# A change to a kernel

A Trainium2 kernel in raw Bass. Each change is traced through the code before it is run; then its result is given, and at the end why.

## The inputs

From the reference program:

~~~python
kernel_name = 'mk_gnn_preln_d2_gnn_r8_c24c81'
~~~

The reference program's inputs, by name, type and shape:

~~~text
x: float32 [12500, 16]
src: int32 [400000]
dst: int32 [400000]
edge_weight: float32 [400000]
L0_gnn_W1: float32 [64, 32]
L0_gnn_b1: float32 [64]
L0_gnn_W2: float32 [16, 64]
L0_gnn_b2: float32 [16]
L1_gnn_w0: float32 [16, 128]
L1_gnn_b0: float32 [128]
L1_gnn_w1: float32 [128, 128]
L1_gnn_b1: float32 [128]
L1_gnn_w2: float32 [128, 128]
L1_gnn_b2: float32 [128]
L1_gnn_w3: float32 [128, 16]
L1_gnn_b3: float32 [16]
~~~

## The kernel

This version passes the check below. Parts that the changes do not touch are left out, as marked.

~~~python
from contextlib import ExitStack
import numpy as np
import concourse.bass as bass
from concourse import mybir
F32 = mybir.dt.float32
I32 = mybir.dt.int32
I16 = mybir.dt.int16
BF16 = mybir.dt.bfloat16
ALU = mybir.AluOpType
ACT = mybir.ActivationFunctionType
AX = mybir.AxisListType
P = 128
U = 8
BE = U * P
# ... lines 15 to 21 stand in the diff
    HID = w1.shape[0]
    NW = -(-N // P)
    NP = NW * P
    PADN = NP - 1
    LASTN = N - (NW - 1) * P
    NT = -(-E // (2 * BE)) * 2 * U
    NB = NT // U
# ... lines 29 to 36 left out
    with ExitStack() as ctx:
        def sb(name, shape, dt=F32):
            return ctx.enter_context(nc.sbuf_tensor(name, shape, dt))
        def sem(name):
            return ctx.enter_context(nc.semaphore(name))
        def dram(name, shape, dt=F32):
            return nc.dram_tensor(name, shape, dt, kind="Internal").ap()
# ... lines 44 to 46 left out
        tab_sheaf = dram("tab_sheaf", (NP, DT))
        tab_gcn = [dram("tab_gcn0", (NP, D)), dram("tab_gcn1", (NP, HID)),
# ... lines 49 to 58 stand in the diff
        srcI = sb("srcI", [P, CT], I32)
        big = sb("big", [P, NP])
        agg = sb("agg", [P, NW, D + 1])
# ... lines 62 to 72 stand in the diff
        rcnt = sb("rcnt", [1, 3, NBR])
        bmm = sb("bmm", [P, 2, 4])
        w1T = sb("w1T", [2 * D, P])
        w2T = sb("w2T", [P, 2 * D])
        wn1 = sb("wn1", [P, 2 * D])
        wn2 = sb("wn2", [D, P])
        b1c = sb("b1c", [P, 1])
        b2r = sb("b2r", [P, 2 * D])
# ... lines 81 to 127 stand in the diff
        nat_in = sem("nat_in")
        nat_f = sem("nat_f")
# ... lines 130 to 139 left out
        hist_end = sem("hist_end")
# ... lines 141 to 146 left out
        tab_out = [sem(f"tab_out{p}") for p in range(5)]
        ix_ready = [sem(f"ix_ready{p}") for p in range(5)]
# ... lines 149 to 154 stand in the diff
        rows_done = sem("rows_done")
        xt_ready = sem("xt_ready")
        xT_done = sem("xT_done")
        xT_copied = sem("xT_copied")
        hid_done = sem("hid_done")
        hid_copied = sem("hid_copied")
        uv_done = sem("uv_done")
        msg_ready = sem("msg_ready")
        sum_done = sem("sum_done")
        sum_copied = sem("sum_copied")
        pool_steps = sem("pool_steps")
        pe_steps = sem("pe_steps")
        dve_steps = sem("dve_steps")
# ... lines 168 to 186 left out
        def gview(p, h):
            flat = g[:, h].rearrange("p u f -> p (u f)")
            return flat[:, 0:U * GF[p]].rearrange("p (u f) -> p u f", f=GF[p])
        def window_sums(p):
            return wide if AF[p] == HID else agg[:, :, 0:AF[p]]
        def visits(eng, b):
            first = eng.value_load(rng[0:1, bass.ds(b, 1), 0:1], min_val=0, max_val=NB * NW - 1)
            end = eng.value_load(rng[0:1, bass.ds(b, 1), 1:2], min_val=1, max_val=NB * NW)
            shift = eng.value_load(rng[0:1, bass.ds(b, 1), 2:3], min_val=-NB * NW, max_val=NW - 1)
            return first, end, shift
        def window(w):
            return nc.s_assert_within(w, 0, NW - 1, skip_runtime_bounds_check_because=(
                "a body's visits go from the window of its least dst to that of its greatest"))
        def roots(act, k):
            v = (st[:, 1, :], st[:, 2, :], st[:, 2, :], st[:, 1, :])[k]
            act.wait_ge(need_root, k + 1)
            act.activation(v, v, ACT.Sqrt).then_inc(root_done, 1)
# ... lines 204 to 209 stand in the diff
                to = to.rearrange("t (c p) -> t c p", p=P)
                sp.dma_start(to[:, 0:FC, :], t[0:FC * P * P].rearrange("(c t p) -> t c p", c=FC, p=P)).then_inc(nat_in, 16)
                sp.dma_start(to[0:LASTT, FC, :], t[FC * P * P:E].rearrange("(t p) -> t p", p=P)).then_inc(nat_in, 16)
            sp.dma_start(xin[:, 0:NW - 1, :], rows(x[0:(NW - 1) * P], D)).then_inc(x_in, 16)
            sp.dma_start(xin[0:LASTN, NW - 1, :], x[(NW - 1) * P:N]).then_inc(x_in, 16)
            sp.dma_start(wn1[0:H0, 0:2 * D], W1).then_inc(wt_in, 16)
            sp.dma_start(wn1[H0:P, 0:D], W1[:, D:2 * D]).then_inc(wt_in, 16)
            sp.dma_start(wn1[H0:P, D:2 * D], W1[:, 0:D]).then_inc(wt_in, 16)
            sp.dma_start(wn2[:, 0:H0], W2).then_inc(wt_in, 16)
            sp.dma_start(wn2[:, H0:P], W2).then_inc(wt_in, 16)
            sp.dma_start(b1c[0:H0, :], b1.rearrange("(h o) -> h o", o=1)).then_inc(consts_dma, 16)
            sp.dma_start(b1c[H0:P, :], b1.rearrange("(h o) -> h o", o=1)).then_inc(consts_dma, 16)
            sp.dma_start(b2r[:, 0:D], b2.partition_broadcast(P)).then_inc(consts_dma, 16)
            sp.dma_start(b2r[:, D:2 * D], b2.partition_broadcast(P)).then_inc(consts_dma, 16)
# ... lines 224 to 227 left out
            sp.dma_start(c3r[:], c3.partition_broadcast(P)).then_inc(consts_dma, 16)
            sp.wait_ge(nat_f, 1)
            for a, t in ((0, src_flat), (1, dst_flat)):
                sp.dma_start(t.rearrange("(c t p) -> t c p", c=CH, p=P),
                             nat[a].rearrange("t (c p) -> t c p", p=P)).then_inc(flat_out, 16)
            sp.wait_ge(flat_out, 32)
            sp.wait_ge(turned_out, 3 * -(-CH // 4))
            sp.dma_start(bodies, dst_flat.rearrange("(r e) -> r e", e=4 * BE)).then_inc(bodies_in, 16)
# ... lines 236 to 240 left out
            sp.dma_start(rows(tab_sheaf, DT), hn[:]).then_inc(tab_out[0], 16)
            def row_loads(b, h):
                for to, t in ((drow[h], dst_flat), (srow[h], src_flat)):
# ... lines 244 to 258 stand in the diff
            for p in range(1, 5):
                sp.wait_ge(tab_ready[p], 1)
                sp.dma_start(rows(tables[p], GF[p]), window_sums(p)).then_inc(tab_out[p], 16)
            sp.wait_ge(y_ready, 1)
            sp.dma_start(rows(out[0:(NW - 1) * P], D), y[:, 0:NW - 1, :]).then_inc(stored, 16)
            sp.dma_start(out[(NW - 1) * P:N], y[0:LASTN, NW - 1, :]).then_inc(stored, 16)
# ... lines 265 to 282 stand in the diff
                                            bass.IndirectOffsetOnAxis(ap=ix[:, h, u:u + 1], axis=0)
                                            ).then_inc(gathered[p][h], 16)
            pool.wait_ge(zeroed, 1)
            for q in range(Q):
# ... lines 287 to 301 stand in the diff
                        pool.sem_inc(pool_steps, 1)
                        pool.indirect_dma_start(acc_src[u % Q],
# ... lines 304 to 309 stand in the diff
                    for h in range(2):
                        b = 2 * i + h
                        pool.wait_ge(ix_ready[p], b + 1)
                        pool.sem_inc(pool_steps, 1)
# ... lines 314 to 322 stand in the diff
                if k >= 2:
# ... lines 324 to 395 stand in the diff
                        for j in range(NU):
                            mm = pe.matmul(bank[3 + j // 4][:, (j % 4) * P:(j % 4 + 1) * P], wg[0][:],
                                           zT[0:D, j, :], start=True, stop=True)
                        mm.then_inc(zH_done[k], 1)
                    pe.wait_ge(zR_copied[k], s + 1)
                    fout = HID if k < 2 else D
                    for j in range(NU):
                        mm = pe.matmul(bank[5 + j // 4][:, (j % 4) * P:(j % 4) * P + fout], zR[:, j, :],
                                       wg[k + 1][:], start=True, stop=True)
                    mm.then_inc(zW_done[k], 1)
            for p in range(1, 5):
                with pe.Fori(0, NB // 2) as i:
                    for h in range(2):
                        b = 2 * i + h
                        first, end, shift = visits(pe, b)
                        pe.wait_ge(gathered[p][h], 16 * U * (i + 1))
# ... lines 412 to 418 stand in the diff
                act.wait_ge(turned, k + 1)
                to = (srcT, dstT, whT)[a][:, c * P:(c + n) * P]
                if a == 2:
                    act.mul(to, bank[1 + k % 2][:, 0:n * P], 0.5).then_inc(turned_out, 1)
                else:
# ... lines 424 to 446 stand in the diff
                for s in range(NW // NU):
                    act.wait_ge(zT_done[k], s + 1)
                    for t in range(-(-NU // 4)):
                        n = min(4, NU - 4 * t)
                        if k == 0:
                            last = act.copy(zT[0:D, 4 * t:4 * t + n, :].rearrange("p u f -> p (u f)"),
# ... lines 453 to 456 left out
                    if k == 0:
                        last.then_inc(zT_copied[k], 1)
# ... lines 459 to 463 left out
                    last.then_inc(zR_copied[k], 1)
        @block.vector
        def _(dve):
            for a in range(2):
                dve.memset(nat[a].bitcast(I32)[:, FC * P:CT], PADN)
            dve.memset(nat[2][:, FC * P:CT], 0.0)
            dve.memset(xin[:], 0.0)
            dve.drain().then_inc(pads_set, 1)
# ... lines 472 to 477 stand in the diff
                last = dve.tensor_copy(nat[a], nat[a].bitcast(I32))
            last.then_inc(nat_f, 1)
            dve.wait_ge(wt_turned, 1)
            dve.tensor_copy(w1T[:], bank[7][0:2 * D, 0:P])
            dve.memset(w2T[:], 0.0)
# ... lines 483 to 535 left out
            for a, t in enumerate((srcT, dstT)):
# ... lines 537 to 540 left out
                dve.tensor_copy(digit[2 * a + 1], digit_i[1])
                dve.drain()
                dve.tensor_scalar(digit_i[1], digit_i[0], P - 1, None, ALU.bitwise_and)
# ... lines 544 to 556 stand in the diff
            dve.tensor_scalar(st[:, 2, :], bank[0][:, 0:NW], 1e-5, None, ALU.max)
            root(st[:, 2, :], 1)
# ... lines 559 to 564 stand in the diff
            next_indices(0, 0, 0)
            next_indices(0, 1, 1)
            v4 = prod.rearrange("p (u k f) -> p u k f", k=7, f=D)
# ... lines 568 to 661 stand in the diff
            dve.drain()
            dve.tensor_tensor(sc[0], sc[0], sc[2], ALU.add)
            dve.drain()
            dve.tensor_tensor(sc[0], sc[0], agg[:, :, 0:D], ALU.add)
# ... lines 666 to 684 left out
            t0 = agg[:, :, 0:D]
            dve.tensor_tensor(t0, xin[:], dinv2[:].unsqueeze(2).to_broadcast([P, NW, D]), ALU.mult)
            dve.drain().then_inc(tab_ready[1], 1)
            def scaled(s, p, n, f):
# ... lines 689 to 694 stand in the diff
                with dve.Fori(0, NB // 2) as i:
                    for h in range(2):
                        b = 2 * i + h
                        first, end, shift = visits(dve, b)
# ... lines 699 to 708 stand in the diff
                            dve.drain()
                        next_indices(p, b + 2, h)
# ... lines 711 to 713 left out
                fin, fout = AF[p], AF[p + 1]
                nxt = window_sums(p + 1)
                for s in range(NW // NU):
                    n = s * NU
                    dve.tensor_tensor(z[:, :, 0:fin], ws[:, n:n + NU, :],
                                      dinv[:, n:n + NU].unsqueeze(2).to_broadcast([P, NU, fin]),
                                      ALU.mult).then_inc(z_ready[k], 1)
# ... lines 721 to 736 left out
def kernel(**inputs):
    import numpy as _np
    import concourse.bacc as _bacc
    from concourse import mybir as _mybir
    from concourse.bass_utils import run_bass_kernel_spmd as _run
    nc = _bacc.Bacc("TRN2", target_bir_lowering=False, num_devices=1)
    arrays, args = {}, []
    for name in _INS:
# ... lines 745 to 750 stand in the diff
    return r.results[0]["out_0"]
~~~

## The check

Each version is built for the chip and then run in the instruction-level simulator with its race detector on. The run must end, and the outputs must be finite and agree with the reference within bounds. A version can fail by a data race, a semaphore race, a deadlock, NaN or inf, wrong values, a read of memory that it has not written, or a refusal by the build. The simulator fills memory that was never written with NaN and refuses most reads of bytes that still belong to an earlier tile.

## Change 1, to the kernel above

~~~diff
--- before.py
+++ after.py
@@ -15,7 +15,24 @@
 Q = 4
 FILL = 32
 NREG = 3
-def build(nc, x, src, dst, edge_weight, W1, b1, W2, b2, w0, c0, w1, c1, w2, c2, w3, c3, out):
+def constants(NW):
+    part = np.arange(P)
+    group = np.arange(P // 16)
+    f = np.concatenate([
+        np.eye(P),
+        part[:, None] + P * np.arange(NW)[None],
+        np.broadcast_to(P * np.arange(NW), (P, NW)),
+        np.where(group < part[:, None] // 16, 2.0 ** 20, group == part[:, None] // 16),
+        2.0 ** (1 - part[:, None] % 16),
+        P * NW + part[:, None],
+        np.ones((P, 1)),
+    ], 1).astype(np.float32)
+    b = np.concatenate([
+        (group == part[:, None] // 16) * 2.0 ** -(part[:, None] % 16),
+        np.broadcast_to(np.repeat(part, U), (P, P * U)),
+    ], 1)
+    return f, b
+def build(nc, x, src, dst, edge_weight, W1, b1, W2, b2, w0, c0, w1, c1, w2, c2, w3, c3, const_f, const_b, out):
     N, D = x.shape
     E = src.shape[0]
     H0 = W1.shape[0]
@@ -49,10 +66,21 @@
                    dram("tab_gcn2", (NP, HID)), dram("tab_gcn3", (NP, D))]
         acc_src = [dram(f"acc_src{q}", (NP + P, D)) for q in range(Q)]
         iota = sb("iota", [P, NP], I16)
-        nodeid = sb("nodeid", [P, NW])
-        ident = sb("ident", [P, P])
-        later = sb("later", [P, P])
-        trash = sb("trash", [P, 1])
+        cf = sb("cf", list(const_f.shape))
+        cb = sb("cb", list(const_b.shape), BF16)
+        k = [0]
+        def column(n):
+            k[0] += n
+            return cf[:, k[0] - n:k[0]]
+        ident = column(P)
+        nodeid = column(NW)
+        winbase = column(NW)
+        bit_w = column(P // 16)
+        bit_t = column(1)
+        trash = column(1)
+        one = column(1)
+        bits = cb[:, 0:P // 16]
+        digits = cb[:, P // 16:].rearrange("p (n u) -> p n u", u=U)
         srcT = sb("srcT", [P, CT])
         dstT = sb("dstT", [P, CT])
         whT = sb("whT", [P, CT])
@@ -62,11 +90,13 @@
         xin = sb("xin", [P, NW, D])
         y = sb("y", [P, NW, D])
         hn = sb("hn", [P, NW, DT])
+        hn3 = sb("hn3", [P, 3, NW, D + 1], BF16)
         g = sb("g", [P, 2, U, HID])
         oh = sb("oh", [P, U, P])
         ix = sb("ix", [P, 2, U], I32)
         six = sb("six", [P, 2, U], I32)
         sums = sb("sums", [P, 2, U, D])
+        cb_zero = sb("cb_zero", [P, U * (D + 1)], BF16)
         rng = sb("rng", [1, NBR, NREG], I32)
         rrow = sb("rrow", [1, 2, NBR])
         rint = sb("rint", [1, 2, NBR], I32)
@@ -81,47 +111,54 @@
         wg = [sb("wg0", [D, HID]), sb("wg1", [HID, HID]), sb("wg2", [HID, HID]), sb("wg3", [HID, D])]
         cg = [sb(f"cg{k}", [HID, 1]) for k in range(3)]
         c3r = sb("c3r", [P, D])
-        xt = sb("xt", [P, U, 2 * D + 1])
+        xt = sb("xt", [P, 2, U, 2 * D + 2])
         st = sb("st", [P, 4, NW])
         dinv = sb("dinv", [P, NW])
         dinv2 = sb("dinv2", [P, NW])
         sm = sb("sm", [P, 8, U, 2])
         dots = sb("dots", [P, U, 7])
+        bitsum = sb("bitsum", [P, U, P // 16])
         nat = [big[:, a * CT:(a + 1) * CT] for a in range(3)]
         bodies = big[0:NBR // 4, 0:4 * BE]
         NTH = NT // 2
         digit = [big[:, a * NTH:(a + 1) * NTH].bitcast(BF16) for a in range(4)]
         digit_i = [big[:, 4 * NTH + a * NT:4 * NTH + (a + 1) * NT].bitcast(I32) for a in range(2)]
-        hist = [g[:, a].rearrange("p u f -> p (u f)").bitcast(BF16)[:, 0:U * (P + NW)] for a in range(2)]
+        hist = [g[:, a].rearrange("p u f -> p (u f)").bitcast(BF16)[:, 0:U * (P + NW)].rearrange(
+            "p (n u) -> p n u", u=U) for a in range(2)]
         off = [0]
         def carve(n):
             off[0] += n
             return big[:, off[0] - n:off[0]]
         drow = [carve(BE) for _ in range(2)]
         srow = [carve(BE) for _ in range(2)]
-        ohT = carve(BE)
-        eq = carve(BE)
-        eqm = carve(BE)
+        ohT = carve(BE // 2).bitcast(BF16)
+        ohs = carve(BE // 2).bitcast(BF16).rearrange("p (n u) -> p n u", u=U)
+        dif = carve(BE)
+        eq = [carve(BE // 2).bitcast(BF16) for _ in range(2)]
         hid = carve(BE)
         xT = carve(BE)
         prod = carve(U * 7 * D)
         uv = carve(U * 2 * D)
         q1 = carve(U * 2 * D)
         q2 = carve(U * 2 * D)
-        msg_d = carve(U * (D + 1)).rearrange("p (u f) -> p u f", f=D + 1)
-        msg_s = carve(U * D).rearrange("p (u f) -> p u f", f=D)
+        MF = 2 * D + 1
+        msg = carve(U * MF).rearrange("p (u f) -> p u f", f=MF)
+        left = carve(U * MF).rearrange("p (u f) -> p u f", f=MF)
+        msg3 = carve(3 * U * MF // 2).bitcast(BF16).rearrange("p (k u f) -> p k u f", k=3, f=MF)
+        drel = carve(U // 2).bitcast(BF16)
         assert off[0] <= NP
         sc = [big[:, k * NW * D:(k + 1) * NW * D].rearrange("p (w f) -> p w f", f=D) for k in range(Q)]
+        agg_rest = big[:, NP - NW * (D + 1):NP].rearrange("p (w f) -> p w f", f=D + 1)
         wide = big[:].rearrange("p (w f) -> p w f", f=HID)
         NU = 7 if NW % 7 == 0 else 2
-        z = sb("z", [P, NU, HID])
-        zT = sb("zT", [P, NU, P])
-        zR = sb("zR", [P, NU, P])
-        assert NW % NU == 0
+        z, zT = g[:, 0, 0:NU, :], g[:, 1, 0:NU, :]
+        zR = oh[:, 0:NU, :]
+        assert NW % NU == 0 and NU <= U
         bank = [ctx.enter_context(nc.psum_tensor(f"bank{k}", [P, 512], F32)) for k in range(8)]
         pT = [bank[1], bank[2]]
         pH = [bank[3], bank[4]]
         consts_dma = sem("consts_dma")
+        iota_made = sem("iota_made")
         x_in = sem("x_in")
         iota_done = sem("iota_done")
         pads_set = sem("pads_set")
@@ -149,6 +186,12 @@
         gathered = [[sem(f"gathered{p}_{h}") for h in range(2)] for p in range(5)]
         oh_ready = [sem(f"oh_ready{p}") for p in range(5)]
         agg_done = [sem(f"agg_done{p}") for p in range(5)]
+        ohs_ready = sem("ohs_ready")
+        parts_ready = sem("parts_ready")
+        xd_full = sem("xd_full")
+        eq_ready = sem("eq_ready")
+        six_ready = sem("six_ready")
+        srows_done = sem("srows_done")
         row_in = [sem("row_in0"), sem("row_in1")]
         ohT_ready = sem("ohT_ready")
         xd_done = sem("xd_done")
@@ -204,6 +247,8 @@
         block = ctx.enter_context(nc.Block())
         @block.sync
         def _(sp):
+            sp.dma_start(cf[:], const_f).then_inc(iota_done, 16)
+            sp.dma_start(cb[:], const_b).then_inc(iota_done, 16)
             sp.wait_ge(pads_set, 1)
             for a, t in enumerate((src, dst, edge_weight)):
                 to = nat[a] if a == 2 else nat[a].bitcast(I32)
@@ -244,15 +289,19 @@
                     sp.dma_start(to, t[bass.ds(b * BE, BE)].partition_broadcast(P)).then_inc(row_in[h], 16)
             row_loads(0, 0)
             row_loads(1, 1)
+            sp.wait_ge(rows_done, 1)
+            sp.wait_ge(srows_done, 1)
+            row_loads(2, 0)
             with sp.Fori(0, NB // 2) as i:
                 for h in range(2):
                     b = 2 * i + h
-                    sp.wait_ge(rows_done, b + 1)
-                    row_loads(b + 2, h)
+                    sp.wait_ge(rows_done, b + 2)
+                    sp.wait_ge(srows_done, b + 2)
+                    row_loads(b + 3, 1 - h)
             for q in range(Q):
                 sp.wait_ge(scattered[q], FILL + 16 * (U // Q) * NB)
-            for h in range(2):
-                sp.wait_ge(row_in[h], 32 * (NB // 2 + 1))
+            for h, n in ((0, NB // 2 + 2), (1, NB // 2 + 1)):
+                sp.wait_ge(row_in[h], 32 * n)
             sp.wait_ge(agg_done[0], 1)
             for q in range(Q):
                 sp.dma_start(sc[q], rows(acc_src[q][0:NP], D)).then_inc(acc_in, 16)
@@ -265,18 +314,7 @@
             sp.wait_ge(stored, 32)
         @block.gpsimd
         def _(pool):
-            pool.iota(iota[:], [[1, NP]], base=0, channel_multiplier=0).then_inc(iota_done, 1)
-            pool.iota(nodeid[:], [[P, NW]], base=0, channel_multiplier=1,
-                      allow_small_or_imprecise_dtypes=True).then_inc(iota_done, 1)
-            pool.iota(trash[:], [[0, 1]], base=NP, channel_multiplier=1,
-                      allow_small_or_imprecise_dtypes=True).then_inc(iota_done, 1)
-            pool.memset(ident[:], 0.0).then_inc(iota_done, 1)
-            pool.memset(later[:], 0.0).then_inc(iota_done, 1)
-            pool.wait_ge(iota_done, 5)
-            pool.affine_select(out=ident[:], in_=ident[:], compare_op=ALU.not_equal, fill=1.0, base=0,
-                               pattern=[[-1, P]], channel_multiplier=1).then_inc(iota_done, 1)
-            pool.affine_select(out=later[:], in_=later[:], compare_op=ALU.is_ge, fill=1.0, base=0,
-                               pattern=[[1, P]], channel_multiplier=-1).then_inc(iota_done, 1)
+            pool.iota(iota[:], [[1, NP]], base=0, channel_multiplier=0).then_inc(iota_made, 1)
             def gather(p, h):
                 for u in range(U):
                     pool.indirect_dma_start(gview(p, h)[:, u, :], None, tables[p],
@@ -287,15 +325,16 @@
                 pool.dma_start(rows(acc_src[q][0:NP], D), y[:]).then_inc(scattered[q], 16)
                 pool.dma_start(acc_src[q][NP:NP + P], y[:, 0, :]).then_inc(scattered[q], 16)
             pool.wait_ge(tab_out[0], 16)
-            pool.wait_ge(ix_ready[0], 1)
-            gather(0, 0)
+            for h in range(2):
+                pool.wait_ge(ix_ready[0], h + 1)
+                gather(0, h)
             with pool.Fori(0, NB // 2) as i:
                 for h in range(2):
                     b = 2 * i + h
-                    pool.wait_ge(ix_ready[0], b + 2)
+                    pool.wait_ge(ix_ready[0], b + 3)
                     pool.sem_inc(pool_steps, 1)
-                    gather(0, 1 - h)
-                    pool.wait_ge(sum_copied, b + 2)
+                    gather(0, h)
+                    pool.wait_ge(six_ready, b + 1)
                     pool.sem_inc(pool_steps, 1)
                     for u in range(U):
                         pool.wait_ge(scattered[u % Q], FILL + 16 * ((U // Q) * b + u // Q))
@@ -304,6 +343,8 @@
                                                 bass.IndirectOffsetOnAxis(ap=six[:, h, u:u + 1], axis=0),
                                                 sums[:, h, u, :], None, compute_op=ALU.add
                                                 ).then_inc(scattered[u % Q], 16)
+            for h in range(2):
+                pool.wait_ge(gathered[0][h], 16 * U * (NB // 2 + 1))
             for p in range(1, 5):
                 pool.wait_ge(tab_out[p], 16)
                 with pool.Fori(0, NB // 2) as i:
@@ -314,9 +355,9 @@
                         gather(p, h)
         @block.tensor
         def _(pe):
-            pe.wait_ge(iota_done, 7)
+            pe.wait_ge(iota_done, 32)
             pe.wait_ge(wt_in, 80)
-            pe.transpose(bank[7][0:2 * D, 0:P], wn1[:], ident[:])
+            pe.transpose(bank[7][0:2 * D, 0:P], wn1[:], ident)
             pe.transpose(bank[7][:, P:P + D], wn2[:], ident[0:D, 0:D]).then_inc(wt_turned, 1)
             pe.wait_ge(nat_f, 1)
             for k, (a, c, n) in enumerate(turn_groups()):
@@ -324,72 +365,99 @@
                     pe.wait_ge(turned_out, k - 1)
                 for j in range(n):
                     mm = pe.transpose(bank[1 + k % 2][:, j * P:(j + 1) * P],
-                                      nat[a][:, (c + j) * P:(c + j + 1) * P], ident[:])
+                                      nat[a][:, (c + j) * P:(c + j + 1) * P], ident)
                 mm.then_inc(turned, 1)
             pe.wait_ge(zeroed, 1)
-            pe.matmul(bank[0][:, 0:NW], ident[:], y[:, 0:NW, 0], start=True, stop=False)
+            pe.matmul(bank[0][:, 0:NW], ident, y[:, 0:NW, 0], start=True, stop=False)
             for a in range(2):
                 pe.sem_inc(hist_mm[a], 1)
             with pe.Fori(0, NB) as b:
                 for a in range(2):
                     pe.wait_ge(hist_oh[a], b + 1)
-                    lo = hist[a][:, 0:U * P].rearrange("p (u n) -> p u n", n=P)
-                    hi = hist[a][:, U * P:].rearrange("p (u n) -> p u n", n=NW)
+                    lo, hi = hist[a][:, 0:P], hist[a][:, P:]
                     for u in range(U):
-                        mm = pe.matmul(bank[0][:, 0:NW], lo[:, u, :], hi[:, u, :], start=False, stop=False)
+                        mm = pe.matmul(bank[0][:, 0:NW], lo[:, :, u], hi[:, :, u], start=False, stop=False)
                     mm.then_inc(hist_mm[a], 1)
-            pe.matmul(bank[0][:, 0:NW], ident[:], y[:, 0:NW, 0], start=False, stop=True).then_inc(hist_end, 1)
+            pe.matmul(bank[0][:, 0:NW], ident, y[:, 0:NW, 0], start=False, stop=True).then_inc(hist_end, 1)
             def sum_at_dst(p, rhs, first, end):
                 with pe.Fori(first, end) as v:
-                    pe.wait_ge(oh_ready[p], v + 1)
                     for u in range(U):
+                        pe.wait_ge(oh_ready[p], U * v + u + 1)
                         mm = pe.matmul(bank[0][:, 0:AF[p]], oh[:, u, :], rhs[:, u, :],
                                        start=(u == 0), stop=(u == U - 1))
                     mm.then_inc(agg_done[p], 1)
             pe.wait_ge(consts_dma, 16 * 12)
             pe.wait_ge(rng_done, 1)
-            xtf = xt[:]
+            zero = cb_zero[:]
+            def rows_of_dst(b, first, end):
+                out = bank[5][:, 0:U * (D + 1)]
+                pe.matmul(out, zero[:, 0:P], zero, start=True, stop=False)
+                with pe.Fori(first, end) as v:
+                    w = window(v + shift_of[0])
+                    pe.wait_ge(ohT_ready, v + 1)
+                    for u in range(U):
+                        for k in range(3):
+                            mm = pe.matmul(bank[5][:, u * (D + 1):(u + 1) * (D + 1)], ohT[:, u * P:(u + 1) * P],
+                                           hn3[:, k, bass.ds(w, 1), :], start=False, stop=False)
+                    mm.then_inc(xd_done, 1)
+                pe.matmul(out, zero[:, 0:P], zero, start=False, stop=True).then_inc(xd_full, 1)
+            def front(b, h, first, end):
+                rows_of_dst(b, first, end)
+                pe.wait_ge(xt_ready, b + 1)
+                for k in range(2):
+                    for u in range(4 * k, 4 * k + 4):
+                        mm = pe.transpose(pT[k][0:2 * D, (u % 4) * P:(u % 4 + 1) * P],
+                                          xt[:, h, u, 0:2 * D], ident)
+                    mm.then_inc(xT_done, 1)
+                for k in range(2):
+                    pe.wait_ge(xT_copied, 2 * b + k + 1)
+                    pe.matmul(pH[k][:], w1T[:], xT[0:2 * D, k * 512:(k + 1) * 512],
+                              start=True, stop=True).then_inc(hid_done, 1)
+                for k in range(2):
+                    pe.wait_ge(hid_copied, 2 * b + k + 1)
+                    for u in range(4 * k, 4 * k + 4):
+                        o = (h * U + u) * 2 * D
+                        mm = pe.matmul(bank[6][:, o:o + 2 * D], hid[:, u * P:(u + 1) * P],
+                                       w2T[:], start=True, stop=True)
+                mm.then_inc(uv_done, 1)
+            def back(b, h, first, end):
+                pe.wait_ge(eq_ready, b + 1)
+                pe.wait_ge(msg_ready, b + 1)
+                pe.wait_ge(sum_copied, b + 1)
+                for u in range(U):
+                    o = u * (D + P // 16)
+                    e = eq[h][:, u * P:(u + 1) * P]
+                    for k in range(3):
+                        pe.matmul(bank[7][:, o:o + D], e, msg3[:, k, u, D + 1:], start=(k == 0), stop=(k == 2))
+                    mm = pe.matmul(bank[7][:, o + D:o + D + P // 16], e, bits, start=True, stop=True)
+                mm.then_inc(sum_done, 1)
+                with pe.Fori(first, end) as v:
+                    pe.wait_ge(ohs_ready, v + 1)
+                    for u in range(U):
+                        for k in range(3):
+                            mm = pe.matmul(bank[0][:, 0:D + 1], ohs[:, :, u], msg3[:, k, u, 0:D + 1],
+                                           start=(u == 0 and k == 0), stop=(u == U - 1 and k == 2))
+                    mm.then_inc(agg_done[0], 1)
+            shift_of = [None]
+            pe.wait_ge(parts_ready, 1)
+            pe.sem_inc(xd_done, 1)
+            first, end, shift_of[0] = visits(pe, 0)
+            front(0, 0, first, end)
             with pe.Fori(0, NB // 2) as i:
+                first, end, _ = visits(pe, 2 * i)
                 for h in range(2):
                     b = 2 * i + h
-                    first, end, shift = visits(pe, b)
-                    with pe.Fori(first, end) as v:
-                        w = window(v + shift)
-                        pe.wait_ge(ohT_ready, v + 1)
-                        for u in range(U):
-                            mm = pe.matmul(bank[5][:, u * (D + 1):(u + 1) * (D + 1)], ohT[:, u * P:(u + 1) * P],
-                                           hn[:, bass.ds(w, 1), 0:D + 1], start=True, stop=True)
-                        mm.then_inc(xd_done, 1)
-                    pe.wait_ge(xt_ready, b + 1)
-                    for k in range(2):
-                        for u in range(4 * k, 4 * k + 4):
-                            mm = pe.transpose(pT[k][0:2 * D, (u % 4) * P:(u % 4 + 1) * P],
-                                              xtf[:, u, 0:2 * D], ident[:])
-                        mm.then_inc(xT_done, 1)
-                    for k in range(2):
-                        pe.wait_ge(xT_copied, 2 * b + k + 1)
-                        pe.matmul(pH[k][:], w1T[:], xT[0:2 * D, k * 512:(k + 1) * 512],
-                                  start=True, stop=True).then_inc(hid_done, 1)
-                    for k in range(2):
-                        pe.wait_ge(hid_copied, 2 * b + k + 1)
-                        for u in range(4 * k, 4 * k + 4):
-                            mm = pe.matmul(bank[6][:, u * 2 * D:(u + 1) * 2 * D], hid[:, u * P:(u + 1) * P],
-                                           w2T[:], start=True, stop=True)
-                    mm.then_inc(uv_done, 1)
-                    pe.wait_ge(msg_ready, b + 1)
-                    pe.wait_ge(sum_copied, b + 1)
-                    for u in range(U):
-                        mm = pe.matmul(bank[7][:, u * D:(u + 1) * D], eq[:, u * P:(u + 1) * P],
-                                       msg_s[:, u, :], start=True, stop=True)
-                    mm.then_inc(sum_done, 1)
-                    sum_at_dst(0, msg_d, first, end)
-            def between(k, wait_first):
+                    first1, end1, shift_of[0] = visits(pe, b + 1)
+                    front(b + 1, 1 - h, first1, end1)
+                    back(b, h, first, end)
+                    first, end = first1, end1
+            def between(k):
                 for s in range(NW // NU):
                     fin = D if k == 0 else HID
                     pe.wait_ge(z_ready[k], s + 1)
                     for j in range(NU):
                         mm = pe.transpose(bank[1 + j // 4][0:fin, (j % 4) * P:(j % 4 + 1) * P],
-                                          z[:, j, 0:fin], ident[:])
+                                          z[:, j, 0:fin], ident)
                     mm.then_inc(zT_done[k], 1)
                     if k == 0:
                         pe.wait_ge(zT_copied[k], s + 1)
@@ -412,7 +480,7 @@
                         pe.sem_inc(pe_steps, 1)
                         sum_at_dst(p, gview(p, h), first, end)
                 if p < 4:
-                    between(p - 1, p)
+                    between(p - 1)
         @block.scalar
         def _(act):
             for k, (a, c, n) in enumerate(turn_groups()):
@@ -424,23 +492,33 @@
                     act.copy(to, bank[1 + k % 2][:, 0:n * P]).then_inc(turned_out, 1)
             roots(act, 0)
             roots(act, 1)
+            def front(b, h, i):
+                for k in range(2):
+                    act.wait_ge(xT_done, 2 * b + k + 1)
+                    act.copy(xT[0:2 * D, k * 512:(k + 1) * 512], pT[k][0:2 * D, :]).then_inc(xT_copied, 1)
+                for k in range(2):
+                    act.wait_ge(hid_done, 2 * b + k + 1)
+                    act.activation(hid[:, k * 512:(k + 1) * 512], pH[k][:], ACT.Relu,
+                                   bias=b1c[:, 0:1]).then_inc(hid_copied, 1)
+                act.wait_ge(row_in[h], 32 * i)
+                for u in range(U):
+                    act.activation(dif[:, u * P:(u + 1) * P], srow[h][:, u * P:(u + 1) * P], ACT.Square,
+                                   bias=srcT[:, bass.ds(b * U + u, 1)], scale=-1.0)
+                act.drain().then_inc(srows_done, 1)
+                act.activation(eq[h], dif, ACT.Relu, bias=one, scale=-1.0).then_inc(eq_ready, 1)
             act.wait_ge(consts_dma, 16 * 12)
+            act.wait_ge(iota_done, 32)
             act.sem_inc(sum_copied, 1)
+            front(0, 0, 1)
             with act.Fori(0, NB // 2) as i:
                 for h in range(2):
                     b = 2 * i + h
-                    for k in range(2):
-                        act.wait_ge(xT_done, 2 * b + k + 1)
-                        act.copy(xT[0:2 * D, k * 512:(k + 1) * 512], pT[k][0:2 * D, :]).then_inc(xT_copied, 1)
-                    for k in range(2):
-                        act.wait_ge(hid_done, 2 * b + k + 1)
-                        act.activation(hid[:, k * 512:(k + 1) * 512], pH[k][:], ACT.Relu,
-                                       bias=b1c[:, 0:1]).then_inc(hid_copied, 1)
+                    front(b + 1, 1 - h, i + 1 + h)
                     act.wait_ge(sum_done, b + 1)
                     for q in range(Q):
                         act.wait_ge(scattered[q], FILL + 16 * (U // Q) * b)
-                    act.copy(sums[:, h].rearrange("p u f -> p (u f)"),
-                             bank[7][:, 0:U * D]).then_inc(sum_copied, 1)
+                    act.copy(sums[:, h], bank[7][:, 0:U * (D + P // 16)].rearrange(
+                        "p (u f) -> p u f", u=U)[:, :, 0:D]).then_inc(sum_copied, 1)
             roots(act, 2)
             roots(act, 3)
             for k in range(3):
@@ -472,6 +550,7 @@
             dve.memset(y[:], 0.0)
             dve.memset(agg[:], 0.0)
             dve.memset(hn[:], 0.0)
+            dve.memset(cb_zero[:], 0.0)
             dve.drain().then_inc(zeroed, 1)
             dve.wait_ge(nat_in, 96)
             for a in range(2):
@@ -544,13 +623,13 @@
                 dve.drain()
                 dve.tensor_copy(digit[2 * a], digit_i[1])
                 dve.drain()
+            dve.wait_ge(iota_done, 32)
             with dve.Fori(0, NB) as b:
                 for a in range(2):
                     dve.wait_ge(hist_mm[a], b + 1)
-                    for k, n, o in ((0, P, 0), (1, NW, U * P)):
-                        d = digit[2 * a + k][:, bass.ds(b * U, U)].unsqueeze(2).to_broadcast([P, U, n])
-                        to = hist[a][:, o:o + U * n].rearrange("p (u n) -> p u n", n=n)
-                        last = dve.tensor_tensor(to, iota[:, 0:n].unsqueeze(1).to_broadcast([P, U, n]), d, ALU.is_equal)
+                    for k, n, o in ((0, P, 0), (1, NW, P)):
+                        d = digit[2 * a + k][:, bass.ds(b * U, U)].unsqueeze(1).to_broadcast([P, n, U])
+                        last = dve.tensor_tensor(hist[a][:, o:o + n], digits[:, 0:n], d, ALU.is_equal)
                     last.then_inc(hist_oh[a], 1)
             dve.wait_ge(hist_end, 1)
             dis = hn[:, :, D]
@@ -559,6 +638,16 @@
             dve.tensor_copy(dis, st[:, 2, :])
             dve.memset(agg[:], 0.0)
             dve.drain().then_inc(tab_ready[0], 1)
+            def three_parts(to, t, rest):
+                dve.tensor_copy(to(0), t)
+                dve.drain()
+                dve.tensor_tensor(rest, t, to(0), ALU.subtract)
+                dve.drain()
+                dve.tensor_copy(to(1), rest)
+                dve.drain()
+                dve.tensor_tensor(to(2), rest, to(1), ALU.subtract)
+            three_parts(lambda k: hn3[:, k], hn[:, :, 0:D + 1], agg_rest)
+            dve.drain().then_inc(parts_ready, 1)
             def next_indices(p, b, h):
                 dve.tensor_copy(ix[:, h, :], srcI[:, bass.ds(b * U, U)]).then_inc(ix_ready[p], 1)
             dve.wait_ge(consts_dma, 16 * 12)
@@ -568,94 +657,113 @@
             uv4 = uv.rearrange("p (u s f) -> p u s f", s=2, f=D)
             q14 = q1.rearrange("p (u s f) -> p u s f", s=2, f=D)
             q24 = q2.rearrange("p (u s f) -> p u s f", s=2, f=D)
+            msg_d, msg_s = msg[:, :, 0:D + 1], msg[:, :, D + 1:]
+            def dst_columns(b, h, i, first, end, shift):
+                dve.wait_ge(row_in[h], 32 * i)
+                dve.sem_inc(dve_steps, 1)
+                with dve.Fori(first, end) as v:
+                    w = window(v + shift)
+                    dve.wait_ge(xd_done, v + 1)
+                    dve.tensor_scalar(ohT, drow[h], nodeid[:, bass.ds(w, 1)], None,
+                                      ALU.is_equal).then_inc(ohT_ready, 1)
+                dve.drain().then_inc(rows_done, 1)
+            def both_ends(b, h, i):
+                dve.wait_ge(gathered[0][h], 16 * U * i)
+                gv = gview(0, h)
+                dve.tensor_copy(xt[:, h, :, 0:D], gv[:, :, 0:D])
+                dve.tensor_copy(xt[:, h, :, 2 * D + 1], gv[:, :, D])
+                dve.wait_ge(xd_full, b + 1)
+                dve.tensor_copy(xt[:, h, :, D:2 * D + 1],
+                                bank[5][:, 0:U * (D + 1)].rearrange("p (u f) -> p u f", f=D + 1))
+                dve.drain().then_inc(xt_ready, 1)
+                next_indices(0, b + 2, h)
+            def messages(b, h):
+                dve.wait_ge(uv_done, b + 1)
+                dve.tensor_tensor(uv.rearrange("p (u f) -> p u f", f=2 * D),
+                                  bank[6][:, h * U * 2 * D:(h + 1) * U * 2 * D].rearrange("p (u f) -> p u f", f=2 * D),
+                                  b2r[:].unsqueeze(1).to_broadcast([P, U, 2 * D]), ALU.add)
+                dve.drain()
+                xs, xd = xt[:, h, :, 0:D], xt[:, h, :, D:2 * D]
+                uu, vv = uv4[:, :, 0, :], uv4[:, :, 1, :]
+                x2 = xt[:, h, :, 0:2 * D].rearrange("p u (s f) -> p u s f", f=D)
+                dve.tensor_tensor(v4[:, :, 0:2, :], uv4, uv4, ALU.mult)
+                dve.tensor_tensor(v4[:, :, 2:4, :], uv4, x2, ALU.mult)
+                dve.tensor_tensor(v4[:, :, 4, :], vv, xs, ALU.mult)
+                dve.tensor_tensor(v4[:, :, 5, :], uu, xd, ALU.mult)
+                dve.tensor_tensor(v4[:, :, 6, :], uu, vv, ALU.mult)
+                dve.drain()
+                dve.tensor_reduce(dots[:], v4, AX.X, ALU.add)
+                dve.drain()
+                r, t1, t2, t3 = sm[:, 0], sm[:, 1], sm[:, 2], sm[:, 3]
+                dve.tensor_scalar(r, dots[:, :, 0:2], 1e-24, -0.5, ALU.max, ALU.mult)
+                dve.drain()
+                dve.reciprocal(r, r)
+                dve.drain()
+                dve.tensor_tensor(t1, dots[:, :, 2:4], r, ALU.mult)
+                dve.drain()
+                dve.tensor_tensor(t2, t1, dots[:, :, 6:7].to_broadcast([P, U, 2]), ALU.mult)
+                dve.drain()
+                dve.tensor_tensor(t2, t2, dots[:, :, 4:6], ALU.add)
+                dve.drain()
+                dve.tensor_tensor(t3[:, :, 0], t2[:, :, 1], r[:, :, 0], ALU.mult)
+                dve.tensor_tensor(t3[:, :, 1], t2[:, :, 0], r[:, :, 1], ALU.mult)
+                dve.drain()
+                dve.tensor_tensor(q14, uv4, t1.unsqueeze(3).to_broadcast([P, U, 2, D]), ALU.mult)
+                dve.tensor_tensor(q24, uv4, t3.unsqueeze(3).to_broadcast([P, U, 2, D]), ALU.mult)
+                dve.drain()
+                dve.tensor_tensor(msg_d[:, :, 0:D], q14[:, :, 0, :], q24[:, :, 1, :], ALU.add)
+                dve.tensor_tensor(msg_s, q14[:, :, 1, :], q24[:, :, 0, :], ALU.add)
+                dve.drain()
+                dve.tensor_tensor(msg_d[:, :, 0:D], msg_d[:, :, 0:D], xs, ALU.add)
+                dve.tensor_tensor(msg_s, msg_s, xd, ALU.add)
+                dve.drain()
+                dve.tensor_tensor(msg_d[:, :, 0:D], msg_d[:, :, 0:D],
+                                  xt[:, h, :, 2 * D + 1:2 * D + 2].to_broadcast([P, U, D]), ALU.mult)
+                dve.tensor_tensor(msg_s, msg_s, xt[:, h, :, 2 * D:2 * D + 1].to_broadcast([P, U, D]), ALU.mult)
+                dve.tensor_copy(msg_d[:, :, D], whT[:, bass.ds(b * U, U)])
+                dve.drain()
+                three_parts(lambda k: msg3[:, k], msg, left)
+                dve.drain().then_inc(msg_ready, 1)
+            def sums_at_dst(b, first, end, shift):
+                with dve.Fori(first, end) as v:
+                    w = window(v + shift)
+                    dve.tensor_scalar(drel, dstT[:, bass.ds(b * U, U)], winbase[:, bass.ds(w, 1)], None, ALU.subtract)
+                    dve.drain()
+                    dve.tensor_tensor(ohs, digits, drel.unsqueeze(1).to_broadcast([P, P, U]),
+                                      ALU.is_equal).then_inc(ohs_ready, 1)
+                    dve.wait_ge(agg_done[0], v + 1)
+                    to = agg[:, bass.ds(w, 1), :].rearrange("p w f -> p (w f)")
+                    dve.tensor_tensor(to, bank[0][:, 0:D + 1], to, ALU.add)
+                    dve.drain()
+            def scatter_rows(b, h):
+                s8 = srcT[:, bass.ds(b * U, U)]
+                rep, tgt = sm[:, 6, :, 0], sm[:, 6, :, 1]
+                dve.tensor_tensor(bitsum[:], bank[7][:, 0:U * (D + P // 16)].rearrange(
+                    "p (u f) -> p u f", u=U)[:, :, D:], bit_w.unsqueeze(1).to_broadcast([P, U, P // 16]), ALU.mult)
+                dve.tensor_scalar(tgt, s8, trash, -1.0, ALU.subtract, ALU.mult)
+                dve.drain()
+                dve.tensor_reduce(rep, bitsum[:], AX.X, ALU.add)
+                dve.drain()
+                dve.tensor_scalar(rep, rep, bit_t, None, ALU.is_ge)
+                dve.drain()
+                dve.tensor_tensor(tgt, tgt, rep, ALU.mult)
+                dve.drain()
+                dve.wait_ge(sum_copied, b + 2)
+                dve.tensor_tensor(six[:, h, :], tgt, s8, ALU.add).then_inc(six_ready, 1)
+            first, end, shift = visits(dve, 0)
+            dst_columns(0, 0, 1, first, end, shift)
+            both_ends(0, 0, 1)
             with dve.Fori(0, NB // 2) as i:
+                first, end, shift = visits(dve, 2 * i)
                 for h in range(2):
                     b = 2 * i + h
-                    first, end, shift = visits(dve, b)
-                    dve.memset(xt[:, :, D:2 * D + 1], 0.0)
-                    dve.wait_ge(row_in[h], 32 * (i + 1))
-                    dve.sem_inc(dve_steps, 1)
-                    with dve.Fori(first, end) as v:
-                        w = window(v + shift)
-                        dve.tensor_scalar(ohT, drow[h], nodeid[:, bass.ds(w, 1)], None,
-                                          ALU.is_equal).then_inc(ohT_ready, 1)
-                        dve.wait_ge(xd_done, v + 1)
-                        dve.tensor_tensor(xt[:, :, D:2 * D + 1],
-                                          bank[5][:, 0:U * (D + 1)].rearrange("p (u f) -> p u f", f=D + 1),
-                                          xt[:, :, D:2 * D + 1], ALU.add)
-                        dve.drain()
-                    dve.wait_ge(gathered[0][h], 16 * U * (i + 1))
-                    gv = gview(0, h)
-                    dve.tensor_copy(xt[:, :, 0:D], gv[:, :, 0:D]).then_inc(xt_ready, 1)
-                    e3 = eq.rearrange("p (u n) -> p u n", n=P)
-                    m3 = eqm.rearrange("p (u n) -> p u n", n=P)
-                    s8 = srcT[:, bass.ds(b * U, U)]
-                    dve.tensor_tensor(e3, srow[h].rearrange("p (u n) -> p u n", n=P),
-                                      s8.unsqueeze(2).to_broadcast([P, U, P]), ALU.is_equal)
-                    dve.drain().then_inc(rows_done, 1)
-                    dve.tensor_tensor(m3, e3, later[:].unsqueeze(1).to_broadcast([P, U, P]), ALU.mult)
-                    dve.drain()
-                    rep, tgt = sm[:, 6, :, 0], sm[:, 6, :, 1]
-                    dve.tensor_reduce(rep, m3, AX.X, ALU.max)
-                    dve.tensor_scalar(tgt, s8, trash[:, 0:1], -1.0, ALU.subtract, ALU.mult)
-                    dve.drain()
-                    dve.tensor_tensor(tgt, tgt, rep, ALU.mult)
-                    dve.drain()
-                    dve.tensor_tensor(six[:, h, :], tgt, s8, ALU.add)
-                    dve.wait_ge(uv_done, b + 1)
-                    dve.tensor_tensor(uv.rearrange("p (u f) -> p u f", f=2 * D),
-                                      bank[6][:, 0:U * 2 * D].rearrange("p (u f) -> p u f", f=2 * D),
-                                      b2r[:].unsqueeze(1).to_broadcast([P, U, 2 * D]), ALU.add)
-                    dve.drain()
-                    xs, xd = xt[:, :, 0:D], xt[:, :, D:2 * D]
-                    uu, vv = uv4[:, :, 0, :], uv4[:, :, 1, :]
-                    x2 = xt[:, :, 0:2 * D].rearrange("p u (s f) -> p u s f", f=D)
-                    dve.tensor_tensor(v4[:, :, 0:2, :], uv4, uv4, ALU.mult)
-                    dve.tensor_tensor(v4[:, :, 2:4, :], uv4, x2, ALU.mult)
-                    dve.tensor_tensor(v4[:, :, 4, :], vv, xs, ALU.mult)
-                    dve.tensor_tensor(v4[:, :, 5, :], uu, xd, ALU.mult)
-                    dve.tensor_tensor(v4[:, :, 6, :], uu, vv, ALU.mult)
-                    dve.drain()
-                    dve.tensor_reduce(dots[:], v4, AX.X, ALU.add)
-                    dve.drain()
-                    r, t1, t2, t3 = sm[:, 0], sm[:, 1], sm[:, 2], sm[:, 3]
-                    dve.tensor_scalar(r, dots[:, :, 0:2], 1e-24, -0.5, ALU.max, ALU.mult)
-                    dve.drain()
-                    dve.reciprocal(r, r)
-                    dve.drain()
-                    dve.tensor_tensor(t1, dots[:, :, 2:4], r, ALU.mult)
-                    dve.drain()
-                    dve.tensor_tensor(t2, t1, dots[:, :, 6:7].to_broadcast([P, U, 2]), ALU.mult)
-                    dve.drain()
-                    dve.tensor_tensor(t2, t2, dots[:, :, 4:6], ALU.add)
-                    dve.drain()
-                    dve.tensor_tensor(t3[:, :, 0], t2[:, :, 1], r[:, :, 0], ALU.mult)
-                    dve.tensor_tensor(t3[:, :, 1], t2[:, :, 0], r[:, :, 1], ALU.mult)
-                    dve.drain()
-                    dve.tensor_tensor(q14, uv4, t1.unsqueeze(3).to_broadcast([P, U, 2, D]), ALU.mult)
-                    dve.tensor_tensor(q24, uv4, t3.unsqueeze(3).to_broadcast([P, U, 2, D]), ALU.mult)
-                    dve.drain()
-                    dve.tensor_tensor(msg_d[:, :, 0:D], q14[:, :, 0, :], q24[:, :, 1, :], ALU.add)
-                    dve.tensor_tensor(msg_s, q14[:, :, 1, :], q24[:, :, 0, :], ALU.add)
-                    dve.drain()
-                    dve.tensor_tensor(msg_d[:, :, 0:D], msg_d[:, :, 0:D], xs, ALU.add)
-                    dve.tensor_tensor(msg_s, msg_s, xd, ALU.add)
-                    dve.drain()
-                    dve.tensor_tensor(msg_d[:, :, 0:D], msg_d[:, :, 0:D],
-                                      gv[:, :, D:D + 1].to_broadcast([P, U, D]), ALU.mult)
-                    dve.tensor_tensor(msg_s, msg_s, xt[:, :, 2 * D:2 * D + 1].to_broadcast([P, U, D]), ALU.mult)
-                    dve.tensor_copy(msg_d[:, :, D], whT[:, bass.ds(b * U, U)])
-                    dve.drain().then_inc(msg_ready, 1)
-                    next_indices(0, b + 2, h)
-                    d8 = dstT[:, bass.ds(b * U, U)].unsqueeze(2).to_broadcast([P, U, P])
-                    with dve.Fori(first, end) as v:
-                        w = window(v + shift)
-                        dve.tensor_tensor(oh[:], iota[:, bass.ds(w * P, P)].unsqueeze(1).to_broadcast([P, U, P]),
-                                          d8, ALU.is_equal).then_inc(oh_ready[0], 1)
-                        dve.wait_ge(agg_done[0], v + 1)
-                        to = agg[:, bass.ds(w, 1), :].rearrange("p w f -> p (w f)")
-                        dve.tensor_tensor(to, bank[0][:, 0:D + 1], to, ALU.add)
-                        dve.drain()
+                    nxt = visits(dve, b + 1)
+                    dst_columns(b + 1, 1 - h, i + 1 + h, *nxt)
+                    both_ends(b + 1, 1 - h, i + 1 + h)
+                    messages(b, h)
+                    sums_at_dst(b, first, end, shift)
+                    scatter_rows(b, h)
+                    first, end, shift = nxt
             dve.wait_ge(acc_in, 16 * Q)
             dve.tensor_tensor(sc[0], sc[0], sc[1], ALU.add)
             dve.tensor_tensor(sc[2], sc[2], sc[3], ALU.add)
@@ -689,6 +797,8 @@
                 return dinv[:, n:n + NU].unsqueeze(2).to_broadcast([P, NU, f])
             for p in range(1, 5):
                 ws = window_sums(p)
+                if p == 1:
+                    dve.wait_ge(iota_made, 1)
                 next_indices(p, 0, 0)
                 next_indices(p, 1, 1)
                 dve.wait_ge(tab_out[p], 16)
@@ -699,10 +809,9 @@
                         with dve.Fori(first, end) as v:
                             w = window(v + shift)
                             for u in range(U):
-                                one = dve.tensor_scalar(oh[:, u, :], iota[:, bass.ds(w * P, P)],
-                                                        dstT[:, bass.ds(b * U + u, 1)], whT[:, bass.ds(b * U + u, 1)],
-                                                        ALU.is_equal, ALU.mult)
-                            one.then_inc(oh_ready[p], 1)
+                                dve.tensor_scalar(oh[:, u, :], iota[:, bass.ds(w * P, P)],
+                                                  dstT[:, bass.ds(b * U + u, 1)], whT[:, bass.ds(b * U + u, 1)],
+                                                  ALU.is_equal, ALU.mult).then_inc(oh_ready[p], 1)
                             dve.wait_ge(agg_done[p], v + 1)
                             to = ws[:, bass.ds(w, 1), :].rearrange("p w f -> p (w f)")
                             dve.tensor_tensor(to, bank[0][:, 0:AF[p]], to, ALU.add)
@@ -745,6 +854,11 @@
         a = _np.ascontiguousarray(inputs[name])
         arrays[f"in_{name}"] = a
         args.append(nc.dram_tensor(f"in_{name}", a.shape, _mybir.dt.from_np(a.dtype), kind="ExternalInput").ap())
+    import ml_dtypes as _ml
+    for name, a in zip(("const_f", "const_b"), constants(-(-inputs["x"].shape[0] // P))):
+        a = a.astype(_ml.bfloat16) if name == "const_b" else a
+        arrays[name] = a
+        args.append(nc.dram_tensor(name, a.shape, _mybir.dt.from_np(a.dtype), kind="ExternalInput").ap())
     out = nc.dram_tensor("out_0", inputs["x"].shape, _mybir.dt.float32, kind="ExternalOutput").ap()
     build(nc, *args, out)
     r = _run(nc, [arrays], core_ids=[0])
~~~

### Trace

1. The hunks, in the diff's order.
 - `constants` builds two DRAM inputs, which fill SBUF `cf` and `cb` under `iota_done`; `iota` moves to `iota_made`.
 - New buffers: `hn3`, `cb_zero`, a doubled `xt`, `bitsum`. `big` is carved anew (bf16 `ohT`, `ohs`, two `eq`, `msg3`, `drel`). `z` and `zT` move into `g`, `zR` into `oh`.
 - New semaphores: `ohs_ready`, `parts_ready`, `xd_full`, `eq_ready`, `six_ready`, `srows_done`.
 - SP loads rows one body further ahead; Pool gathers two bodies ahead.
 - PE splits into `front(b+1)` and `back(b)`, using banks 5, 6 in halves, and 7 with bit sums.
 - ACT computes `eq`. DVE is split into `dst_columns`, `both_ends`, `messages`, `sums_at_dst` and `scatter_rows`.
 - `oh_ready` for p≥1 counts per u.

2. Constants: who writes before the first read? Two DMAs of 16 give 32. PE, ACT and DVE each wait for `iota_done` 32 before use. The 32 is the full total, so the skill page on DMA counts is satisfied. The first printed use of `iota` is in p=1, after `iota_made`. This closes.

3. Does the bit trick equal the old `later` mask? For edge n, an earlier group contributes at least 2^20·2^-15 = 32, above the largest threshold 2. In its own group an earlier edge gives at least 2^(1-n%16), while its own bit plus later bits stay below that. So `rep` is 1 exactly when an earlier edge has the same src, as before. `eq` is relu(1-d²): 1 at d=0, and 0 for integer |d|≥1. In `drel`, bf16 is exact to 256, and larger or negative values never round into 0..127. The three bf16 parts keep fp32 accuracy. Values hold.

4. Row loads. Buffer 0 takes bodies 0, 2, ..., NB+2, so NB/2+2 loads; buffer 1 takes NB/2+1. SP's last waits use those counts. `rows_done` and `srows_done` each reach NB+1 (bodies 0..NB), and SP's last need is b+2 = NB+1. DVE and ACT both wait for `row_in` at 32·i before their done increments, and the refill waits for both. For h=0 body 2i+1 needs i+1; for h=1 body 2i+2 needs i+2. The counts meet.

5. Do the longer indices stay in range? `row_loads(NB+2)` and `next_indices(0, NB+2)` need at least NB+3 bodies. The lines that define `CT` and `NBR` are left out, so this cannot be closed from print. `visits(·, NB)` needs a defined range for a padded body; its computation is left out too. The carve total is also subject to `assert off[0] <= NP`.

6. Pool. `both_ends(b)` gives `ix_ready` b+3 after its drain, and the gather of body b+2 into the same `g` half follows. `messages` now reads the src factor from `xt` column 2D+1, not from `g`, so nothing reads the half late. `ix[:, h]` is rewritten after the `gathered` wait. The last gathers are waited by Pool before p=1.

7. Bank 5. The zero matmul with `start=True` clears and sets the columns, the visits accumulate, and `xd_full` closes. DVE copies after `xd_full`; PE's next clear follows its wait for `xt_ready`, which DVE raises after the drain. For `ohT`: visit 0 needs `xd_done` 1, the seed; visit 1 needs 2, after PE's visit 0. Ordered.

8. Cycle check. PE runs `front(b+1)` then `back(b)`; DVE runs `both_ends(b+1)` then `messages(b)`. PE's `back(0)` needs `eq_ready` 1 (ACT's first front), `msg_ready` 1 and `sum_copied` 1 (seed). ACT's copy of body 0 needs `sum_done` 1 and the fill count 32. DVE's `six` then needs `sum_copied` 2, and Pool's scatter needs `six_ready` 1. A middle body repeats this with the fill count 32 higher and every other count one higher. At b=NB-1 the extra front of body NB is consumed by PE, ACT and DVE's `both_ends`. No cycle.

9. Reuse of `eq`, `msg3`, `xt`. ACT writes `eq[1-h]` for b+1 after `sum_done` b, which ended PE's read. DVE rewrites `msg3` after the last `agg_done` of body b, which PE signals after its reads. `xt[1-h]` is free because `messages(b-1)` waited for `uv_done`. `ohs` is rewritten after `agg_done`. These are ordered.

10. Bank 6: may PE write one half while DVE reads the other? PE's `front(b+1)` writes half 1-h after `xt_ready`, `xT_copied` and `hid_copied`; DVE reads half h in `messages(b)` after raising that `xt_ready`. No semaphore orders them, though the bytes are disjoint. The skill's PSUM page counts one bank × quadrant as a collision only when accesses coincide. DVE's read comes one small index copy after `xt_ready`, whereas PE must first finish transposes, two ACT copies, hidden matmuls and ReLUs. Coincidence is unlikely; the order rests on time.

11. Bank 7: DVE's bit sums are read before `dve.wait_ge(sum_copied, b + 2)`, so ACT's read of the same bank is unordered with it. Both only read, and the values cannot change. PE's next write waits for `sum_copied` and for `msg_ready`, which DVE raises after `scatter_rows`. Only a bank-granular check would object.

12. Late stages. `z`, `zT` and `zR` alias `g` and `oh`. DVE writes `z` after the last `agg_done[p]`, and the next gather waits for `tab_out`. `oh_ready` 8v+u+1 matches eight increments per visit. The `sc` loads into `big` wait for all scatters, which follow `six_ready` NB and so every reader in `big`.

13. Weighed: counts, values and byte ordering close. What remains is bank sharing without shared bytes (6, then 7) and the tail indices in unprinted definitions. The riskiest new access is PE's write of the other half of bank 6; disjoint columns and the long chain behind `xt_ready` keep it apart. The forecast is a pass, with a bank conflict as the main alternative.

Verdict before the run: it passes the check (chance of passing: 64 in 100).

### Result

The version failed with a data race.

~~~text
PsumBankConflict: PSUM bank conflict (core 0): PE WRITE(bank6) and the earlier DVE READ(bank6) both use PSUM bank 6, partitions 0-31, and nothing orders them: the earlier instruction is DVE instruction #1635 and engine PE is only synchronized with DVE instructions through #1633.
Prior Instruction I-3684 : DVE TensorTensor wait:S[uv_done]>=R[DVE_tmp_3592] out=[dt.float32@big_set+10112:[[12544, 128], [1, 256]]] in=[dt.float32@bank6_set:[[512, 128], [1, 256]], dt.float32@b2r_set:[[32, 128], [0, 8], [1, 32]]] op=AluOpType.add 
Current Instruction I-1080 :  PE Matmult wait:S[hid_copied]>=R[PE_tmp_1071] out=[dt.float32@bank6_set+256:[[512, 128], [1, 32]]] in=[dt.float32@w2T_set:[[32, 128], [1, 32]], dt.float32@big_set+7168:[[12544, 128], [1, 128]]] start_tensor_calc=True stop_tensor_calc=True tile_size=(128, 128) tile_position=(0, 0) 
~~~

## Trying a fix

Step 10 names this pair: DVE #1635 reads bank 6 columns 0-255, PE writes from column 256, and PE knows DVE only through #1633, likely by `xt_ready`'s drain. The read must precede that drain. Step 11's unordered bank 7 reads need `sum_copied` first.

~~~diff
--- before.py
+++ after.py
@@ -678,10 +678,10 @@
                 dve.drain().then_inc(xt_ready, 1)
                 next_indices(0, b + 2, h)
-            def messages(b, h):
+            def take_uv(b, h):
                 dve.wait_ge(uv_done, b + 1)
                 dve.tensor_tensor(uv.rearrange("p (u f) -> p u f", f=2 * D),
                                   bank[6][:, h * U * 2 * D:(h + 1) * U * 2 * D].rearrange("p (u f) -> p u f", f=2 * D),
                                   b2r[:].unsqueeze(1).to_broadcast([P, U, 2 * D]), ALU.add)
-                dve.drain()
+            def messages(b, h):
                 xs, xd = xt[:, h, :, 0:D], xt[:, h, :, D:2 * D]
                 uu, vv = uv4[:, :, 0, :], uv4[:, :, 1, :]
@@ -739,4 +739,5 @@
                 s8 = srcT[:, bass.ds(b * U, U)]
                 rep, tgt = sm[:, 6, :, 0], sm[:, 6, :, 1]
+                dve.wait_ge(sum_copied, b + 2)
                 dve.tensor_tensor(bitsum[:], bank[7][:, 0:U * (D + P // 16)].rearrange(
                     "p (u f) -> p u f", u=U)[:, :, D:], bit_w.unsqueeze(1).to_broadcast([P, U, P // 16]), ALU.mult)
@@ -749,5 +750,4 @@
                 dve.tensor_tensor(tgt, tgt, rep, ALU.mult)
                 dve.drain()
-                dve.wait_ge(sum_copied, b + 2)
                 dve.tensor_tensor(six[:, h, :], tgt, s8, ALU.add).then_inc(six_ready, 1)
             first, end, shift = visits(dve, 0)
@@ -760,4 +760,5 @@
                     nxt = visits(dve, b + 1)
                     dst_columns(b + 1, 1 - h, i + 1 + h, *nxt)
+                    take_uv(b, h)
                     both_ends(b + 1, 1 - h, i + 1 + h)
                     messages(b, h)
~~~

`take_uv(b, h)` reads bank 6 before the drain in `both_ends(b + 1)`, so `xt_ready` b+2 orders PE's next write behind it, and that drain also covers `uv`. `uv_done` b+1 comes from PE's earlier front, so no cycle arises. ACT's `sum_copied` b+2 needs only `sum_done` and earlier scatters, so the earlier wait on bank 7 closes too. The remaining risk is another conflict or a tail index hidden behind this stop. Chance of passing: 80 in 100.

The patched version passed the check.

The pass confirms that the bank 6 pair is ordered; the bank 7 hunk was never tested alone, and the patched version was not run on a chip. The patch cures the fault but also holds the transposes behind the read. "must precede that drain" is too strong: a semaphore from the read to PE's write would do. "need `sum_copied` first" is too strong in the same way: the two reads of bank 7 need an order, and either order would do. "needs only `sum_done` and earlier scatters" omits the waits of ACT's `front(b + 1)`.

## Why change 1 failed

The rule comes from the message: two engines may not use the same PSUM bank and partitions unless something orders them. In the earlier kernel the next body's `xt_ready` followed this body's `uv` read on the in-order DVE, and PE also passed `msg_ready` before the next body. The Trainium skill's PSUM page says disjoint columns of one bank × quadrant still collide when accesses overlap in time. Whether they would overlap here was not run.

The trace in hindsight. Step 10 reached the exact pair and found that "No semaphore orders them", then closed it with "Coincidence is unlikely; the order rests on time". It assumed that a long ACT and PE chain counts as order. The check runs a race detector, so the missing edge was already the failure. Listing the DVE increments that `front` waits on, with `xt_ready` last, and placing the `uv` read after it shows this.

Step 11 is also false in "Both only read, and the values cannot change". The same page counts reads against reads, ScalarE with VectorE included, and says colliding readers mostly get wrong data. So "Only a bank-granular check would object" is false too: the chip would object if the two reads overlapped in time. The failing version left ACT's copy out of bank 7 and DVE's `bitsum` read unordered. The patched version moves `dve.wait_ge(sum_copied, b + 2)` ahead of that read in `scatter_rows`, so it lacks that fault. Step 13 is right that neither bank has shared bytes, but false in "disjoint columns and the long chain behind `xt_ready` keep it apart": neither of them orders the two accesses.

To carry over. When two engines use one PSUM bank, as when it is split into halves so that one engine can run a body ahead, find the semaphore waits that place each access of one engine before or after those of the other, reads against reads included, by bank and quadrant; disjoint columns and a long chain of other work supply no order.
